# Earlier start of split-precision matmuls on the high halves, and a re-timed schedule for the weight-sum building, accumulating DMAs, partial stores and reloads

A Trainium2 kernel in raw Bass, reviewed for correctness before it was run.

## The reference

~~~python
import numpy as np
import jax
import jax.numpy as jnp
def _softmax(x, axis=-1):
    return jax.nn.softmax(x, axis=axis)
def _gelu(x):
    return jax.nn.gelu(x, approximate=True)
def _silu(x):
    return jax.nn.silu(x)
def _sigmoid(x):
    return jax.nn.sigmoid(x)
def _layernorm(x, axis=-1, eps=1e-05):
    m = jnp.mean(x, axis=axis, keepdims=True)
    v = jnp.var(x, axis=axis, keepdims=True)
    return (x - m) / jnp.sqrt(v + eps)
def _scatter_add(tgt, idx, src, axis=0):
    return tgt.at[idx].add(src)
def _segment_sum(src, seg, n):
    return jax.ops.segment_sum(src, seg, n)
kernel_name = 'mk_cond_resid_d2_seqx_r2_b89433'
def setup_inputs(seed: int=0):
    np.random.seed(seed)
    _w = jnp.asarray
    def _rec_inputs():
        import jax
        import jax.numpy as jnp
        _rk = jax.random.key(seed)
        x = -0.000125 + 0.9999 * jax.random.normal(jax.random.fold_in(_rk, 1), (32, 128, 2048), jnp.float32)
        _lenS = 128 - jax.random.randint(jax.random.fold_in(_rk, 7), (32,), 0, max(1, 128 // 4) + 1, jnp.int32)
        _lenS2 = 128 - jax.random.randint(jax.random.fold_in(_rk, 8), (32,), 0, max(1, 128 // 4) + 1, jnp.int32)
        itok_B_1_7 = jax.random.randint(jax.random.fold_in(_rk, 11), (32,), 1, 8, jnp.int32)
        itok_B_1_14 = jax.random.randint(jax.random.fold_in(_rk, 12), (32,), 1, 15, jnp.int32)
        return (x, itok_B_1_7, itok_B_1_14)
    x, itok_B_1_7, itok_B_1_14 = _rec_inputs()
    def _L0_cond_setup():
        import jax, jax.numpy as jnp
        import numpy as np
        B, S, D_IN, D_OUT = (4, 1024, 2048, 2048)
        N_ADAPTERS, MAX_RANK = (8, 16)
        key = jax.random.key(seed)
        ks = jax.random.split(key, 7)
        x = jax.random.normal(ks[0], (B, S, D_IN), dtype=jnp.float32)
        weight = jax.random.normal(ks[1], (D_OUT, D_IN), dtype=jnp.float32) * (1.0 / np.sqrt(D_IN))
        bias = jax.random.normal(ks[2], (D_OUT,), dtype=jnp.float32) * 0.01
        lora_a_weights = jax.random.normal(ks[3], (N_ADAPTERS, MAX_RANK, D_IN), dtype=jnp.float32) * (1.0 / np.sqrt(D_IN))
        lora_b_weights = jax.random.normal(ks[4], (N_ADAPTERS, D_OUT, MAX_RANK), dtype=jnp.float32) * 0.02
        scaling_factors = jax.random.uniform(ks[5], (N_ADAPTERS,), dtype=jnp.float32, minval=0.5, maxval=2.0)
        adapter_id = jax.random.randint(ks[6], (B,), 0, N_ADAPTERS, dtype=jnp.int64)
        return {'x': x, 'weight': weight, 'bias': bias, 'lora_a_weights': lora_a_weights, 'lora_b_weights': lora_b_weights, 'scaling_factors': scaling_factors, 'adapter_id': adapter_id}
    _L0_cond_all = _L0_cond_setup()
    _L0_cond_in = {k: v for k, v in _L0_cond_all.items() if k in ('weight', 'bias', 'lora_a_weights', 'lora_b_weights', 'scaling_factors')}
    del _L0_cond_all
    def _L1_cond_setup():
        import jax, jax.numpy as jnp
        import numpy as np
        B, S, D_IN = (8, 1024, 2048)
        A, D_OUT = (16, 2048)
        key = jax.random.key(seed)
        k1, k2, k3 = jax.random.split(key, 3)
        x = jax.random.normal(k1, (B, S, D_IN), dtype=jnp.float32)
        weight = jax.random.normal(k2, (A, D_OUT, D_IN), dtype=jnp.float32) * 0.02
        adapter_ids = jax.random.randint(k3, (B,), 0, A, dtype=jnp.int64)
        return {'x': x, 'weight': weight, 'adapter_ids': adapter_ids}
    _L1_cond_all = _L1_cond_setup()
    _L1_cond_in = {k: v for k, v in _L1_cond_all.items() if k in ('weight',)}
    del _L1_cond_all
    return {'x': x, 'itok_B_1_7': itok_B_1_7, 'itok_B_1_14': itok_B_1_14, 'L0_cond_weight': _L0_cond_in['weight'], 'L0_cond_bias': _L0_cond_in['bias'], 'L0_cond_lora_a_weights': _L0_cond_in['lora_a_weights'], 'L0_cond_lora_b_weights': _L0_cond_in['lora_b_weights'], 'L0_cond_scaling_factors': _L0_cond_in['scaling_factors'], 'L1_cond_weight': _L1_cond_in['weight']}
def reference(x, itok_B_1_7, itok_B_1_14, L0_cond_weight, L0_cond_bias, L0_cond_lora_a_weights, L0_cond_lora_b_weights, L0_cond_scaling_factors, L1_cond_weight):
    import jax
    import jax.numpy as jnp
    def _L0_cond_ref(x, weight, bias, lora_a_weights, lora_b_weights, scaling_factors, adapter_id):
        import jax, jax.numpy as jnp
        import numpy as np
        B, S, D_IN, D_OUT = (4, 1024, 2048, 2048)
        N_ADAPTERS, MAX_RANK = (8, 16)
        base = jnp.einsum('bsi,oi->bso', x, weight) + bias
        a_sel = lora_a_weights[adapter_id]
        b_sel = lora_b_weights[adapter_id]
        scale = scaling_factors[adapter_id]
        low = jnp.einsum('bsi,bri->bsr', x, a_sel)
        delta = jnp.einsum('bsr,bor->bso', low, b_sel)
        return base + scale[:, None, None] * delta
    def _L1_cond_ref(x, weight, adapter_ids):
        import jax, jax.numpy as jnp
        import numpy as np
        B, S, D_IN = (8, 1024, 2048)
        A, D_OUT = (16, 2048)
        w = weight[adapter_ids]
        return jnp.einsum('bij,bkj->bik', x, w)
    x = x + _L0_cond_ref(x, L0_cond_weight, L0_cond_bias, L0_cond_lora_a_weights, L0_cond_lora_b_weights, L0_cond_scaling_factors, itok_B_1_7)
    x = x + _L1_cond_ref(x, L1_cond_weight, itok_B_1_14)
    return x
_drawn_inputs = setup_inputs
def setup_inputs(seed=0):
    import zlib
    import numpy as np
    out = dict(_drawn_inputs(seed))
    spreads = {}
    factors = {'L0_cond_bias': 8.0}
    for name, (base, spread) in spreads.items():
        noise = np.random.default_rng([zlib.crc32(name.encode()), seed]).standard_normal(out[name].shape)
        drawn = base * np.exp(spread * noise) if base else spread * noise
        out[name] = jnp.asarray(drawn.astype(out[name].dtype))
    for name, factor in factors.items():
        out[name] = (out[name] * factor).astype(out[name].dtype)
    return out
~~~

## The kernel before

This version passed the check below.

Parts that the change does not touch are left out, as marked.

~~~python
from contextlib import ExitStack
import concourse.bass as bass
from concourse import mybir
F32 = mybir.dt.float32
F32R = mybir.dt.float32r
I32 = mybir.dt.int32
ALU = mybir.AluOpType
P = 128
NB = 32
T = 16
HT = 8
G = 4
NG = 2
NQ = 8
NA = 8
RANK = 16
NW = 16
C1 = 4
PART = (1, 0, 3, 2)
NU = 8
K = 7
NRAW = 8
NS = 6
NOST = 4
IDS = 5 * NB + 3
STEP = 2048.0
WARM = 12
MM = 0.2267
STEP_US = 48 * MM
LEAD = 13.0
XS_AHEAD = 6.0
X_ROLE = {"b11": (0, 0), "b12": (0, 1), "b21": (1, 0), "b22": (1, 1)}
W_ROLE = {"a11": (0, 0), "a12": (0, 1), "a21": (1, 0), "a22": (1, 1)}
X_PLAIN = (("x", 0, 0), ("x", 1, 0), ("x", 0, 0), ("t", 0), ("x", 1, 1), ("x", 1, 1), ("t", 1))
X_ADDED = {2: (0, 1), 3: (1, 1), 4: (0, 1), 6: (1, 0)}
X_SAVED = {2: 0, 3: 1}
W_PLAIN = (("w", 0, 0), ("w", 0, 1), ("s", 0), ("s", 1), ("s", 2), ("s", 3), ("w", 1, 1))
UNIT = (1, 0, -1, 0, 1, 0, 1)
ORDER = [(0, 0), (0, 1), (1, 0), (1, 1)] + [(g, n) for g in range(NG) for n in range(2, K)]
GRP, NUM = zip(*ORDER)
POS = {gn: q for q, gn in enumerate(ORDER)}
SLOT = ({"X": 0, "Y": 1, "Q": 2, "Z": 1}, {"P": 1, "X": 2, "Y": 2, "Q": 0, "Z": 1})
TARGET = (("X", "Y", "Q", "X", "X", "Z", "X"), ("P", "Y", "Q", "X", "X", "Z", "X"))
STORES = {(0, "Y"): 1, (1, "P"): 2, (0, "Z"): 3, (1, "Z"): 4, (0, "X"): 1, (1, "Q"): 2, (1, "Y"): 1, (0, "Q"): 2, (1, "X"): 3}
FREE_BEHIND = {(1, "P"): (0, "Y"), (0, "Q"): (1, "Y"), (1, "Q"): (0, "X"), (0, "Z"): (1, "P"), (1, "Z"): (0, "Z")}
HOME = {"Y": (0, 0), "Z": (0, 1), "X": (1, 0), "Q": (1, 1)}
MADE_OF = ((1, 0), (1, 1), (0, 0), (0, 1))
MADE = ((1, "m1", 0), (2, "m2", 3))
MADE_FROM = 10.0
MADE_EVERY = 12.0
ADD_FROM = 104.0
ADD_EVERY = 6.5
class Eight:
    t = ("b11", "b21", "b11", "b21", "b12", "b22", "b12", "b22")
    w = ("a11", "a12", "a21", "a22", "a11", "a12", "a21", "a22")
    blk = (None, 0, None, 2, None, 1, None, 3)
    new_t = (0, 1, 4, 5)
    fresh = (0, 2, 4, 6)
    turn = (0, 2, 4, 6)
    first = (1, 3, 5, 7)
    last = {0: 1, 2: 3, 1: 5, 3: 7}
    x_need = ("b11", "b21", "b12", "b22")
    x_done = (("b11", 0), ("b21", 1), ("b12", 4), ("b22", 5))
    w_need = ("a11", "a12", "a21", "a22")
    w_done = (("a11", 4), ("a12", 5), ("a21", 6), ("a22", 7))
class Seven:
    t = ("b11", "b21", "b11", "b11", "b12", "b22", "b21")
    w = ("a11", "a12", "a11", "a21", "a11", "a12", "a22")
    blk = (0, 0, 1, 3, 3, 1, 2)
    new_t = (0, 1, 2, 3, 4, 5, 6)
    fresh = (0, 1, 3)
    turn = (0, 1, 2, 3, 4, 5, 6)
    first = (0, 2, 3, 6)
# ... lines 74 to 78 left out
PLAIN = (0,)
FORM = [Eight if q in PLAIN else Seven for q in range(NG * K)]
STEPS = [(q, i) for q in range(NG * K) for i in range(len(FORM[q].t))]
NSTEP = len(STEPS)
BEGIN = [STEPS.index((q, 0)) for q in range(NG * K)]
TILES = [(role, h) for role in FORM[POS[0, 2]].w_need for h in range(2)]
# ... lines 85 to 113 left out
SETS, X_SLOT, X_STEP, PRIOR_EV, PRIOR_X = place_steps()
# ... lines 115 to 121 left out
XS, X_FREED = place_tiles([f.x_need for f in FORM], [f.x_done for f in FORM])
WS, W_FREED = place_tiles([f.w_need for f in FORM], [f.w_done for f in FORM])
# ... lines 124 to 153 left out
        return (12 if b[4] == 0 else 6) * MM
    return {"W": 12 * MM, "LA": 2.1, "LB": 0.24}[b[0]]
def program(nc, xt, x1, a0, w0, w1, bt, bias, ids, scal, eye, out):
    blocks = plan_blocks()
    at = {b: n for n, b in enumerate(blocks)}
    ts, te, now = [], [], 0.0
    for b in blocks:
        ts.append(now)
        now += cost_of(b)
        te.append(now)
    end1 = te[at["W", NSTEP - 1, 3]]
    def t_of(s):
        if s < 0:
            return s * STEP_US
        return ts[at["W", s, 0]] if s < NSTEP else end1 + (s - NSTEP) * STEP_US
    def ev_key(s, ot):
        return te[at["W", s, ot if s == NSTEP - 1 else 3]] + 0.4 + 0.1 * ot
    def made_key(p):
        return MADE_FROM + MADE_EVERY * p
    def s_slot(b):
        return (3 * b[3] + b[4]) % NS
    def yadd_key(q, ot):
        key = te[at["LB", q, ot]] + 0.3
        if q == 0 and ot >= HT:
            key = max(key, end1 + (7.4 if ot < 12 else 17.0) + 0.2 * ot)
        return key
    def first_free(n):
        if n < 4:
            return max(s for s in range(NSTEP) if X_SLOT[s] == n // 2)
        return max(w for w in range(2 * NSTEP) if w % 3 == n - 4) // 2
    splits = []
    for s, (q, i) in enumerate(STEPS):
        for h in range(2):
            key = t_of(s) + (24 * h - 48) * MM + (3.2 if FORM[q] is Seven and (i, h) == (4, 0) else 0.25)
            splits.append((key - (6.0 if s == 0 else 0.0), "W", (s, h)))
        if X_STEP[s] == s:
            for c in range(2):
                splits.append((t_of(s - 1) + 0.2 + 1.6 * c - (6.0 if s == 0 else 0.0), "T", (s, c)))
    weights = [b for b in blocks if b[0] == "S"]
    for n, b in enumerate(weights):
        if n >= NS:
            m = n - NS
# ... lines 196 to 199 left out
        key = end1 + 0.2 + 1.5 * (n - 2) if 2 <= n < NS else free + 0.2
        splits.append((max(key, ts[at[b]] - LEAD), "S", b[1:]))
    for q in range(NQ):
        for b in range(G):
# ... lines 204 to 223 left out
    splits.sort(key=lambda t: (t[0], t[1], t[2]))
    number = {(kind, *index): n for n, (_, kind, index) in enumerate(splits)}
    split_key = {(kind, *index): key for key, kind, index in splits}
    def lo_key(*what):
        return split_key[what] + 1.2
    loads = []
    for q in range(NG * K):
        n = NUM[q]
        for role in X_ROLE:
            for c in range(2):
                if q == 0:
                    key = -30.0 + {"b11": 1.5, "b21": 6.0, "b12": 16.0, "b22": 18.0}[role] + 1.2 * c
                else:
                    key = lo_key("T", X_FREED[q][role][1], c) + 1.5
                loads.append((key, "x", (q, role, c)))
                if n in X_SAVED:
                    loads.append((key + 22.0, "xsave", (q, role, c)))
        for role in W_ROLE:
            for h in range(2):
                if q == 0:
                    key = -30.0 + {"a11": 1.0, "a12": 4.0, "a21": 10.0, "a22": 13.0}[role] + 1.2 * h
                else:
                    key = lo_key("W", W_FREED[q][role][1], h) + 1.5
                loads.append((key, "w", (q, role, h)))
    for p in range(8):
        for i in range(4):
            loads.append((made_key(p) - 12.0 + 0.1 * i, "made", (p, i)))
        for n in range(2):
            loads.append((made_key(p) + 3.0 + 3.0 * n, "keep", (p, n)))
            loads.append((ADD_FROM - 30.0 + 4.0 * (8 * n + p), "base", (n + 1, p)))
    tile_no = [None] * NRAW
    free_at = []
    for role in ("a21", "a11", "a12", "a22"):
        for h in range(2):
            step = BEGIN[-1] + dict(FORM[-1].w_done)[role]
            free_at.append((WS[NG * K - 1][role] * 2 + h, lo_key("W", step, h) + 1.0, ("W", step, h)))
    free_at = {k: (key, what) for k, key, what in free_at}
    raw_user = {k: what for k, (_, what) in free_at.items()}
    free_at = {k: key for k, (key, _) in free_at.items()}
    raw_of, raw_prior, raw_fill, fills = {}, {}, {}, [0] * NRAW
    for key, kind, index in splits:
        if kind not in ("S", "BS"):
            continue
        what = (kind, *index)
        k = min(free_at, key=lambda i: free_at[i])
        raw_of[what], raw_prior[what] = k, raw_user[k]
        fills[k] += 32 if kind == "BS" else 16
        raw_fill[what] = fills[k]
        loads.append((free_at[k], "raw", what))
        raw_user[k], free_at[k] = what, key + 1.5
    adds, sums = [], []
    for q in range(NG * K):
        n, s0 = NUM[q], BEGIN[q]
        for role in ("a11", "a22"):
            for h in range(2):
# ... lines 279 to 284 left out
        if n in X_ADDED:
            for role in X_ROLE:
                for c in range(2):
                    adds.append((lo_key("T", X_FREED[q][role][1], c) + 10.5, "acc", (q, role, c)))
        if FORM[q] is Eight:
            continue
        for h in range(2):
            adds.append((t_of(s0 - 2 + h) + 0.3, "s1", (q, h)))
            adds.append((t_of(s0 + h) + 0.3, "s2", (q, h)))
            adds.append((t_of(s0 + 2) + 0.3 + 2.5 * h, "s4", (q, h)))
            adds.append((t_of(s0 + 3) + 0.3 + 2.5 * h, "s3", (q, h)))
        for c in range(2):
            sums.append((t_of(s0 - 1) + 6.0 + 0.1 * c, "t3", (q, c)))
            sums.append((t_of(s0 - 1) + 8.3 if c == 0 else t_of(s0) + 6.5, "t2", (q, c)))
            sums.append((t_of(s0) + 8.0 + 0.1 * c, "t4", (q, c)))
            sums.append((t_of(s0 + 1) + 8.0 + 0.1 * c, "t1", (q, c)))
    for g in range(NG):
        q3 = POS[g, 3]
        z_at = {0: (q3, 3), 1: (q3 + 1, 2), 3: (q3 + 1, 3), 2: (q3 + 1, 4)}
        if FORM[q3] is Eight:
            z_at = {0: (q3, 4), 2: (q3, 6), 1: (q3, 7), 3: (q3 + 1, 2)}
        w_at = {0: (q3 + 2, 2), 2: (q3 + 2, 3), 3: (q3 + 2, 4), 1: (q3 + 3, 2)}
        for blk in range(4):
            for oh in range(2):
                for name, (q, i) in (("z", z_at[blk]), ("w", w_at[blk])):
                    sums.append((t_of(BEGIN[q] + i) + 8.3 + 0.1 * oh, name, (g, blk, oh)))
    for p in range(8):
        for n in range(2):
            adds.append((made_key(p) + 3.0 * n, MADE[n][1], (p,)))
        for n in range(1, 4):
            adds.append((ADD_FROM + ADD_EVERY * (8 * (n - 1) + p), "more", (n, p)))
    for key, kind, index in splits:
        if kind == "S" and index[2] // 2 == PART[index[1]]:
            adds.append((key - 1.0, "eye", index))
    adds.sort(key=lambda t: (t[0], t[1], t[2]))
    pool_no, count = {}, 0
    for _, kind, index in adds:
        if kind not in ("acc", "more"):
            count += 1
            pool_no[(kind, *index)] = count
    sums.sort()
    sum_no = {(kind, *index): i + 1 for i, (_, kind, index) in enumerate(sums)}
    fast, slow = [], []
    for s, (q, i) in enumerate(STEPS):
        if evicts(s):
            for ot in range(4):
                (fast if NUM[q] in (0, 2) and i in FORM[q].first else slow).append((ev_key(s, ot), s, ot))
    fast.sort()
    slow.sort()
    ev_no = {(s, ot): i + 1 for rows in (fast, slow) for i, (_, s, ot) in enumerate(rows)}
    by_copy = {(s, ot) for _, s, ot in fast}
    def out_no(q, kc, b):
        return (q * C1 + kc) * G + b
    for g in range(NG):
        for name, n in (("Y", 1), ("Z", 5), ("X", 6), ("Q", 4)):
            for blk in range(4):
                key = ev_key(last_step(POS[g, n], blk), 3) + 1.2
                if name == "Q":
                    key = max(k for k, kind, index in sums if kind == "w" and index[:2] == (g, blk)) + 3.0
                if name == "Z":
                    key = t_of(BEGIN[POS[g, 6]]) + (3.0 + 5.0 * blk if g == 0 else 1.5 * (0, 2, 3, 1)[blk] - 7.0)
                if (g, name) == (0, "X") and blk:
                    key += 10.0
                loads.append((key, "store", (g, name, blk)))
    for blk in range(4):
        loads.append((ev_key(last_step(POS[1, 0], blk), 3) + 6.0, "store", (1, "P", blk)))
        loads.append((t_of(BEGIN[POS[0, 6]] + 4) + 11.0 * blk, "back", (blk,)))
    la_key = ev_key(last_step(NG * K - 2, 2), 3) + 6.0
    for q in range(NQ):
        if q == 0:
            loads += [(la_key + kh, "la", (0, kh)) for kh in range(2)]
            for b in range(G):
                loads.append((la_key - XS_AHEAD, "xs", (0, 0, b)))
                loads.append((t_of(BEGIN[-1]) - 3.0, "xs", (0, 1, b)))
                loads.append((t_of(BEGIN[-1] + 3) + 5.0, "y", (0, 0, 2, b)))
                loads.append((ev_key(NSTEP - 2, 3) + 7.0, "y", (0, 1, 0, b)))
                loads.append((ev_key(NSTEP - 1, 3) + 3.0, "y", (0, 1, 1, b)))
        else:
            begin = ts[at["S", q - 1, 0, 0, 0]]
            first = te[at["LA", q - 1, 0]] + 45.0 if q > 1 else te[at["LA", 0, 0]] + 6.0
            second = te[at["LA", q - 1, 1]] + 30.0 if q > 1 else te[at["LA", 0, 1]] + 6.0
            loads.append((first, "la", (q, 0)))
            loads.append((second, "la", (q, 1)))
            for b in range(G):
                if q > 1:
                    loads.append((ts[at["S", q - 2, 2, 0, 0]] + 2.0 + 10.0 * b, "xs", (q, 0, b)))
                    loads.append((te[at["LA", q, 0]] + 0.5 + 5.0 * b, "xs", (q, 1, b)))
                    loads.append((lo_key("Y", q - 1, 0, b, 2) + 1.0 + 4.0 * b, "y", (q, 0, 2, b)))
                else:
                    loads.append((second + 2.0, "xs", (q, 0, b)))
                    loads.append((te[at["LA", q, 0]] + 0.5, "xs", (q, 1, b)))
                    loads.append((begin + 24.0 + 3.0 * b, "y", (q, 0, 2, b)))
                loads.append((begin + 46.0 + 9.0 * b, "y", (q, 1, 2, b)))
        for kc in range(C1):
            for b in range(G):
                end = te[at["S", q, kc, NU - 1, max(0, b - 1)]]
                loads.append((end + 3.0, "out", (q, kc, b)))
    loads.append((1.0, "const", ()))
    loads.sort(key=lambda t: (t[0], t[1], t[2]))
    with ExitStack() as ctx:
        def sem(name):
            return ctx.enter_context(nc.semaphore(name))
        def sb(name, shape, dt=F32, where=ctx):
            return where.enter_context(nc.sbuf_tensor(name, shape, dt))
# ... lines 389 to 426 left out
        bank = [ctx.enter_context(nc.psum_tensor(f"acc{i}", [P, 512], F32)) for i in range(8)]
# ... lines 428 to 463 left out
        w_sums = nc.dram_tensor("w_sums", (4, 2, 2, 2, P, 1024), F32).ap()
        x_sums = nc.dram_tensor("x_sums", (NG, 2, 2, 2, 2, P, 1024), F32).ap()
        x_part = nc.dram_tensor("x_part", (4, P, 2048), F32).ap()
        y0 = nc.dram_tensor("y0", (NB, 2, P, 1024), F32).ap()
# ... lines 468 to 492 left out
        def w_ready(eng, q, role, h):
            if ("unit", q, role, h) in pool_no:
                eng.wait_ge(s_pool, pool_no["unit", q, role, h])
            else:
                w_loaded(eng, q, role, h)
# ... lines 498 to 501 left out
        def free_slot(eng, g, name, blk):
            if (g, name) in FREE_BEHIND:
                stored(eng, *FREE_BEHIND[g, name], blk)
        def blk_view(slot, blk):
            return acc[:, slot, blk, :].rearrange("p (b m) -> p b m", b=G)
        def tile_view(slot, blk, ot):
            return blk_view(slot, blk)[:, :, P * ot:P * ot + P]
        def made_tile(p, i):
# ... lines 510 to 538 left out
        def acca_of(q, b):
            return la_bank(q)[32 * b:32 * b + 32, P * b:P * b + P]
        def s_bank(kc, b):
            return bank[4 * (kc % 2) + b]
        def x_half(q, kh, b):
# ... lines 544 to 607 left out
        def _(eng):
# ... lines 609 to 614 left out
            def load_x(q, role, c):
                g, n = ORDER[q]
                slot = XS[q][role]
                if q:
                    was, s = X_FREED[q][role]
                    eng.wait_ge(s_lo, number["T", s, c] + 1)
                    x_saved(eng, q - 1, was, c)
                k, j = X_ROLE[role]
# ... lines 623 to 625 left out
                else:
# ... lines 627 to 629 left out
                    src = x_sums[g, i, k, j, c]
                eng.dma_start(x_tile(q, role, c), src).then_inc(s_xb[slot][c], 16)
            def save_x(q, role, c):
                k, j = X_ROLE[role]
# ... lines 634 to 636 left out
            def load_w(q, role, h):
                n = NUM[q]
                if q:
                    eng.wait_ge(s_lo, number["W", W_FREED[q][role][1], h] + 1)
                o, k = W_ROLE[role]
                what = W_PLAIN[n]
# ... lines 643 to 661 left out
            def store_y0(g, name, blk):
                slot = SLOT[g][name]
                if name == "P":
                    for ot in range(4):
                        ev_done(eng, last_step(POS[1, 0], blk), ot)
                    eng.dma_start(x_part[blk], acc[:, slot, blk, :]).then_inc(s_y0[slot][blk], 16)
                    return
                big_o, big_j = HOME[name]
# ... lines 670 to 678 left out
                dst = y0[b0:b0 + G, big_o, :, 512 * o:512 * o + 512].rearrange("b p n -> p b n")
                eng.dma_start(dst, blk_view(slot, blk)).then_inc(s_y0[slot][blk], 16)
            def part_back(blk):
                stored(eng, 0, "Q", blk)
                stored(eng, 1, "P", blk)
                eng.dma_start(acc[:, SLOT[1]["X"], blk, :], x_part[blk]).then_inc(s_back[blk], 16)
            def y0_stored(slot, blks=range(4)):
                for blk in blks:
                    eng.wait_ge(s_y0[slot][blk], 16 * (2, 4, 3)[slot])
            def load_raw(what):
                k, user = raw_of[what], raw_prior[what]
                eng.wait_ge(s_lo, number[user] + 1)
                if what[0] == "BS":
                    _, q, half, two = what
# ... lines 693 to 704 left out
            for key, kind, index in loads:
# ... lines 706 to 748 left out
                elif kind == "y":
                    q, half, part, b = index
                    cols = slice(0, 1024) if part == 2 else slice(512 * part, 512 * part + 512)
                    if q:
                        for p in (0, 1) if (q, half) == (1, 1) else (2,):
                            eng.wait_ge(s_lo, number["Y", q - 1, half, b, p] + 1)
                    elif b == 0 and half == 0:
                        y0_stored(0)
# ... lines 757 to 766 left out
                elif kind == "out":
# ... lines 768 to 771 left out
                    dst = out[bass.ds(batch, 1), :, PART[kc] * 512:PART[kc] * 512 + 512]
                    eng.dma_start(dst.rearrange("a p n -> (a p) n"), ost[:, i % NOST, :]).then_inc(s_out[i % NOST], 16)
                else:
                    eng.dma_start(scal_s[:], scal).then_inc(s_const, 16)
# ... lines 776 to 779 left out
        def _(eng):
# ... lines 781 to 787 left out
            for key, kind, index in adds:
# ... lines 789 to 821 left out
                elif kind == "s2":
                    q, h = index
                    beside(eng, BEGIN[q] - 1 + h)
                    eng.wait_ge(s_lo, number["W", BEGIN[q], h] + 1)
                    eng.wait_ge(s_pool, pool_no["s1", q, h])
                    s1, a11 = w_tile(q, "a21", h), w_tile(q, "a11", h)
                    ins = eng.tensor_tensor(a11, s1, a11, ALU.subtract)
                elif kind == "s4":
                    q, h = index
                    beside(eng, BEGIN[q] + 1)
                    eng.wait_ge(s_lo, number["W", BEGIN[q] + 1, h] + 1)
                    eng.wait_ge(s_pool, pool_no["s2", q, h])
                    s2, a12 = w_tile(q, "a11", h), w_tile(q, "a12", h)
                    ins = eng.tensor_tensor(a12, a12, s2, ALU.subtract)
                elif kind == "s3":
                    q, h = index
                    beside(eng, BEGIN[q] + 2)
                    eng.wait_ge(s_lo, number["W", BEGIN[q] + 2, h] + 1)
                    eng.wait_ge(s_pool, pool_no["s4", q, h])
                    s2, a22 = w_tile(q, "a11", h), w_tile(q, "a22", h)
# ... lines 842 to 859 left out
        def _(eng):
# ... lines 861 to 864 left out
            for key, what, n, index in scalar_tasks:
                if what == "ev1":
                    q, kc, b = index
                    if n >= NOST:
                        eng.wait_ge(s_out[n % NOST], 16 * (n // NOST))
                    eng.wait_ge(s_mm, at["S", q, kc, NU - 1, max(0, b - 1)] + 1)
                    eng.copy(ost[:, n % NOST, :], s_bank(kc, b)[:]).then_inc(s_ev1, 1)
                    continue
                if what == "ev":
# ... lines 874 to 879 left out
                    eng.wait_ge(s_mm, at["W", s, ot] + 1)
                    eng.copy(tile_view(slot, blk, ot), by_batch(bank_at(s, ot))).then_inc(s_copy, 1)
                    continue
                kind = splits[n][1]
                if kind == "W":
# ... lines 885 to 888 left out
                    else:
                        eng.wait_ge(s_pool, pool_no[("s2", "s1", "s3", "s4")[i - 2], q, h])
                    tile = 2 * s + h - 3
                    if tile >= 0:
# ... lines 893 to 902 left out
                elif kind == "Y":
# ... lines 904 to 911 left out
                    else:
                        eng.wait_ge(s_lo, number["T", NSTEP - 1, 1] + 1)
                elif kind == "BS":
                    q, half, two = index
# ... lines 916 to 924 left out
                    for r in (32, 0):
                        ins = eng.copy(bs[r:r + 32, two, :], src)
                    ins.then_inc(s_hi, 1)
                    continue
                else:
# ... lines 930 to 940 left out
                src, hi, _ = split_views(kind, index)
                eng.copy(hi, src).then_inc(s_hi, 1)
        @block.vector
        def _(eng):
# ... lines 945 to 968 left out
            for key, what, n, index in vector_tasks:
# ... lines 970 to 993 left out
                if what in ("t1", "t2", "t3", "t4"):
# ... lines 995 to 1001 left out
                    elif what == "t2":
                        eng.wait_ge(s_lo, number["T", BEGIN[q], c] + 1)
                        eng.wait_ge(s_sum, sum_no["t3", q, c])
                        x_saved(eng, q, "b11", c)
                        ins = eng.tensor_tensor(b11, b11, b12, ALU.add)
                    elif what == "t4":
                        eng.wait_ge(s_lo, number["T", BEGIN[q] + 1, c] + 1)
                        eng.wait_ge(s_sum, sum_no["t2", q, c])
                        x_saved(eng, q, "b21", c)
                        ins = eng.tensor_tensor(b21, b21, b11, ALU.subtract)
                    else:
                        eng.wait_ge(s_lo, number["T", BEGIN[q] + 2, c] + 1)
                        eng.wait_ge(s_sum, sum_no["t4", q, c])
                        ins = eng.tensor_tensor(b11, b22, b11, ALU.subtract)
# ... lines 1016 to 1101 left out
                kind = splits[n][1]
                eng.wait_ge(s_hi, n + 1)
                if kind == "BS":
                    _, two = index[1:]
                    src = raw[0:2 * RANK, raw_of[(kind,) + index], :]
                    eng.tensor_tensor(bs[64:96, two, :], src, bs[0:32, two, :], ALU.subtract).then_inc(s_lo, 1)
                    continue
                src, hi, lo = split_views(kind, index)
                eng.tensor_tensor(lo, src, hi, ALU.subtract).then_inc(s_lo, 1)
        @block.tensor
        def _(eng):
            eng.wait_ge(s_ones, 2)
            eng.wait_ge(s_key, 2)
            for side in range(2):
                c = (NB + 1) * side
                eng.matmul(acca[0:NB, c:c + NB], ones, near[:, side, :], start=True, stop=True)
                ins = eng.matmul(acca[0:NB, c + NB:c + NB + 1], near[:, side, :], ones[:, 0:1], start=True, stop=True)
            ins.then_inc(s_count, 1)
            eng.wait_ge(s_hi, 1)
            for i in range(WARM):
                eng.matmul(bank_at(0, 0)[:], tx[:, X_SLOT[0], 0, 0:P], tx[:, X_SLOT[0], 0, 0:512], start=True, stop=True)
            for blk in blocks:
                if blk[0] == "W":
                    _, s, ot = blk
                    if blk == ("W", 0, 1):
                        eng.wait_ge(s_key, 9)
                        eng.matmul(acca[0:1, 128:128 + NB], index_col, put, start=True, stop=True)
                        eng.matmul(acca[0:1, 128 + NB:128 + 2 * NB], id14_col, put, start=True, stop=True)\
                            .then_inc(s_put, 1)
                        eng.wait_ge(s_key, 10)
                        eng.matmul(order_at[:, 0:NB], wide, put, start=True, stop=True).then_inc(s_put, 1)
                    if blk == ("W", 1, 2):
                        eng.wait_ge(s_order, 2)
                    if blk == ("W", NSTEP - 8, 0):
                        eng.wait_ge(s_order, 4)
                        differ = load_flags(eng, 3, 1)
                    q, i = STEPS[s]
                    if ot == 0 and X_STEP[s] == s:
                        for c in range(2):
                            eng.wait_ge(s_lo, number["T", s, c] + 1)
                    if ot % 2 == 0:
                        eng.wait_ge(s_lo, number["W", s, ot // 2] + 1)
                    if PRIOR_EV[s] is not None:
                        ev_done(eng, PRIOR_EV[s], ot)
                    if (s, ot) == (NSTEP - 4, 3):
                        eng.wait_ge(s_low, 2)
                    k, c = (2 * s + ot // 2) % 3, ot % 2
                    dst = bank_at(s, ot)[:]
                    fresh = i in FORM[q].fresh
                    for kt in range(4):
                        col = 512 * c + P * ((kt - c) % 4)
                        wh, wl = ws1[:, k, 0, col:col + P], ws1[:, k, 1, col:col + P]
                        xh, xl = (tx[:, X_SLOT[s], v, 512 * kt:512 * kt + 512] for v in range(2))
                        eng.matmul(dst, wh, xh, start=fresh and kt == 0, stop=False, skip_group_check=True)
                        eng.matmul(dst, wh, xl, start=False, stop=False, skip_group_check=True)
                        ins = eng.matmul(dst, wl, xh, start=False, stop=(kt == 3), skip_group_check=True)
                    ins.then_inc(s_mm, 1)
                elif blk[0] == "LA":
                    _, q, kh = blk
                    eng.wait_ge(s_la[kh], 16 * G * (q + 1))
                    eng.wait_ge(s_xs[kh], 16 * G * (q + 1))
                    if q == 0 and kh == 0:
                        ev_done(eng, NSTEP - 6, 3)
                        eng.wait_ge(s_mask, 3)
                    elif q == 1 and kh == 0:
                        ev_done(eng, NSTEP - 1, 3)
                    elif kh == 0:
                        eng.wait_ge(s_ev1, out_no(q - 2, 3, 3) + 1)
                    for t in range(HT):
                        for b in range(G):
                            ins = eng.matmul(acca_of(q, b), la_s[:, kh, b, 32 * t:32 * t + 32],
                                             x_half(q, kh, b)[:, P * t:P * t + P],
                                             start=(kh == 0 and t == 0), stop=(kh == 1 and t == HT - 1),
                                             tile_position=(0, 32 * b), skip_group_check=True)
                    ins.then_inc(s_mm, 1)
                elif blk[0] == "LB":
                    _, q, ot = blk
                    half = ot // HT
                    dst = bank[lb_bank(q, ot)]
                    if ot == 0:
                        eng.wait_ge(s_low, 2 * q + 2)
                    if ot % HT == 0:
                        eng.wait_ge(s_lo, max(number["BS", q, half, two] for two in range(2)) + 1)
                    earlier = [o for o in range(HT * half, ot) if lb_bank(q, o) == lb_bank(q, ot)]
                    if earlier:
                        eng.wait_ge(s_ya, T * q + earlier[-1] + 1)
# ... lines 1188 to 1191 left out
                    for two in range(2):
                        cols = slice(2 * P * two, 2 * P * two + 2 * P)
                        ins = eng.matmul(dst[:, cols], bs[0:96, two, P * (ot % HT):P * (ot % HT) + P],
                                         lows[0:96, cols], start=True, stop=True, skip_group_check=True)
                    ins.then_inc(s_mm, 1)
                else:
                    _, q, kc, u, j = blk
                    lanes = ((0, 1), (2,), (3,))[j]
                    if u == 0:
                        for b in lanes:
                            if kc == 0:
                                if q:
                                    eng.wait_ge(s_ev1, out_no(q - 1, 2, b) + 1)
                                else:
                                    eng.wait_ge(s_ya, 4 + b + 1)
                            elif kc == 1:
                                if b == 3 and q + 1 < NQ:
                                    eng.wait_ge(s_low, 2 * q + 4)
                                elif q:
                                    eng.wait_ge(s_ev1, out_no(q - 1, 3, b) + 1)
                                else:
                                    eng.wait_ge(s_ya, T)
                            elif q + 1 < NQ:
                                eng.wait_ge(s_ya, T * (q + 1) + (4 if kc == 2 else 12) + b + 1)
                            else:
                                eng.wait_ge(s_ev1, out_no(q, kc - 2, b) + 1)
                    if kc == 0 and u in (0, 4):
                        for b in lanes:
                            part = 0 if q == 0 and u else 2
                            eng.wait_ge(s_lo, number["Y", q, u // 4, b, part] + 1)
                    if q == kc == 0 and u == 6:
                        for b in lanes:
                            eng.wait_ge(s_lo, number["Y", 0, 1, b, 1] + 1)
                    eng.wait_ge(s_lo, number[blk] + 1)
                    n = s_slot(blk)
                    for s2 in range(2):
                        unit = (2 * u + s2 + HT) % T
                        wh, wl = (ws2[:, n, w, 512 * s2:512 * s2 + 512] for w in range(2))
                        if j == 2:
                            slot = differ[q] + (n - 1)
                            wh, wl = (ws2[:, bass.ds(slot, 1), w, 512 * s2:512 * s2 + 512]
                                      .rearrange("p a n -> p (a n)") for w in range(2))
                        for b in lanes:
                            dst = s_bank(kc, b)[:]
                            yh, yl = (ops[:, unit, w, P * b:P * b + P] for w in range(2))
                            begin, end = u == 0 and s2 == 0, u == NU - 1 and s2 == 1
                            eng.matmul(dst, yh, wh, start=begin, stop=False)
                            eng.matmul(dst, yh, wl, start=False, stop=False)
                            ins = eng.matmul(dst, yl, wh, start=False, stop=end)
                    ins.then_inc(s_mm, 1)
def kernel(x, itok_B_1_7, itok_B_1_14, L0_cond_weight, L0_cond_bias, L0_cond_lora_a_weights,
           L0_cond_lora_b_weights, L0_cond_scaling_factors, L1_cond_weight):
    import numpy as np
    import concourse.bacc as bacc
    from concourse.bass_utils import run_bass_kernel_spmd as run
    c = np.ascontiguousarray
    x = np.asarray(x)
    at = np.arange(NB)
    quad, lane, id14 = at // G, at % G, np.asarray(itok_B_1_14)
    places = np.where(lane < 2, 2 * quad + lane, NB // 2 + 2 * quad + lane - 2)
    a_t = np.asarray(L0_cond_lora_a_weights).reshape(NA, RANK, 2, HT, P).transpose(0, 2, 4, 3, 1)
    a0 = np.zeros((NA, 2, 2, P, HT, 2 * RANK), np.float32)
    a0[:, 0, :, :, :, :RANK] = a_t
    a0[:, 1, :, :, :, RANK:] = a_t
    x_p = x.reshape(2, 4, G, P, 4, 2, 2, P)
    w_p = np.asarray(L0_cond_weight).reshape(4, 2, 2, P, 4, 4, P).transpose(0, 4, 1, 6, 2, 5, 3)
    w_p = np.stack([np.roll(w_p[:, :, :, :, s], -s, axis=4) for s in range(2)], axis=4)
    arrays = {
        "xt": c(x.reshape(NB, P, 2, HT, P).transpose(0, 2, 4, 3, 1)).reshape(NB, 2, P, HT * P),
        "x1": c(x_p.transpose(0, 4, 1, 5, 7, 6, 2, 3)).reshape(2, 4, 4, 2, P, 1024),
        "a0": a0.reshape(NA, 2, 2, P, HT * 2 * RANK),
        "w0": c(w_p).reshape(4, 4, 2, P, 1024),
        "w1": c(np.asarray(L1_cond_weight).reshape(NW, C1, 512, NU, 2, P).transpose(0, 1, 3, 5, 4, 2))
        .reshape(NW, C1, NU, P, 1024),
        "bt": c(np.asarray(L0_cond_lora_b_weights).transpose(0, 2, 1)),
        "bias": c(np.asarray(L0_cond_bias).reshape(T, P).T),
        "ids": c(np.hstack([np.tile(id14, (NB, 1)), id14[:, None], np.tile(at, (NB, 1)), at[:, None],
                            np.asarray(itok_B_1_7)[:, None], at[:, None] < at, STEP * (at[:, None] > at),
                            np.tile(places, (NB, 1))]).astype(np.int32)),
        "scal": c(np.broadcast_to(np.concatenate([np.asarray(L0_cond_scaling_factors), np.arange(NA)])
                                  .astype(np.float32), (P, 2 * NA))),
        "eye": np.tile(np.eye(P, dtype=np.float32), (1, 2)),
    }
    nc = bacc.Bacc("TRN2", target_bir_lowering=False, num_devices=1, dynamic_dma_scratch_size=1024)
    aps = {name: nc.dram_tensor(name, a.shape, mybir.dt.from_np(a.dtype), kind="ExternalInput").ap()
           for name, a in arrays.items()}
    o = nc.dram_tensor("out", (NB, P, T * P), F32, kind="ExternalOutput").ap()
# ... lines 1279 to 1282 left out
~~~

## The change

The tensor engine used to wait until both the high and the low half of an operand were ready. It now starts each block on the high×high products after `s_hi` and waits for `s_lo` only before the products that read a low half. The products inside a block are reordered to give the vector engine that slack. The schedule keys of the `made`, `keep`, `base` and `more` steps, of the group-0 `X` stores and of the `back` reloads are spread out, so that DMA and GpSimd work lands where it is needed and not in a burst. The warm-up is shortened by two matmuls.

~~~diff
--- before.py
+++ after.py
@@ -23,9 +23,9 @@
 NS = 6
 NOST = 4
 IDS = 5 * NB + 3
 STEP = 2048.0
-WARM = 12
+WARM = 10
 MM = 0.2267
 STEP_US = 48 * MM
 LEAD = 13.0
 XS_AHEAD = 6.0
@@ -45,12 +45,11 @@
 FREE_BEHIND = {(1, "P"): (0, "Y"), (0, "Q"): (1, "Y"), (1, "Q"): (0, "X"), (0, "Z"): (1, "P"), (1, "Z"): (0, "Z")}
 HOME = {"Y": (0, 0), "Z": (0, 1), "X": (1, 0), "Q": (1, 1)}
 MADE_OF = ((1, 0), (1, 1), (0, 0), (0, 1))
 MADE = ((1, "m1", 0), (2, "m2", 3))
-MADE_FROM = 10.0
-MADE_EVERY = 12.0
-ADD_FROM = 104.0
-ADD_EVERY = 6.5
+MADE_AT = (10.0, 22.0, 34.0, 46.0, 58.0, 70.0, 130.0, 146.0)
+ADD_FROM = (116.0, 196.0, 396.0)
+ADD_EVERY = (10.0, 10.0, 8.0)
 class Eight:
     t = ("b11", "b21", "b11", "b21", "b12", "b22", "b12", "b22")
     w = ("a11", "a12", "a21", "a22", "a11", "a12", "a21", "a22")
     blk = (None, 0, None, 2, None, 1, None, 3)
@@ -168,9 +167,11 @@
         return ts[at["W", s, 0]] if s < NSTEP else end1 + (s - NSTEP) * STEP_US
     def ev_key(s, ot):
         return te[at["W", s, ot if s == NSTEP - 1 else 3]] + 0.4 + 0.1 * ot
     def made_key(p):
-        return MADE_FROM + MADE_EVERY * p
+        return MADE_AT[p]
+    def add_key(n, p):
+        return ADD_FROM[n - 1] + ADD_EVERY[n - 1] * p
     def s_slot(b):
         return (3 * b[3] + b[4]) % NS
     def yadd_key(q, ot):
         key = te[at["LB", q, ot]] + 0.3
@@ -249,9 +250,9 @@
         for i in range(4):
             loads.append((made_key(p) - 12.0 + 0.1 * i, "made", (p, i)))
         for n in range(2):
             loads.append((made_key(p) + 3.0 + 3.0 * n, "keep", (p, n)))
-            loads.append((ADD_FROM - 30.0 + 4.0 * (8 * n + p), "base", (n + 1, p)))
+            loads.append((add_key(n + 1, 0) - 44.0 + 4.0 * p, "base", (n + 1, p)))
     tile_no = [None] * NRAW
     free_at = []
     for role in ("a21", "a11", "a12", "a22"):
         for h in range(2):
@@ -311,9 +312,9 @@
     for p in range(8):
         for n in range(2):
             adds.append((made_key(p) + 3.0 * n, MADE[n][1], (p,)))
         for n in range(1, 4):
-            adds.append((ADD_FROM + ADD_EVERY * (8 * (n - 1) + p), "more", (n, p)))
+            adds.append((add_key(n, p), "more", (n, p)))
     for key, kind, index in splits:
         if kind == "S" and index[2] // 2 == PART[index[1]]:
             adds.append((key - 1.0, "eye", index))
     adds.sort(key=lambda t: (t[0], t[1], t[2]))
@@ -343,13 +344,13 @@
                     key = max(k for k, kind, index in sums if kind == "w" and index[:2] == (g, blk)) + 3.0
                 if name == "Z":
                     key = t_of(BEGIN[POS[g, 6]]) + (3.0 + 5.0 * blk if g == 0 else 1.5 * (0, 2, 3, 1)[blk] - 7.0)
                 if (g, name) == (0, "X") and blk:
-                    key += 10.0
+                    key = t_of(BEGIN[POS[1, 2]]) + {1: 5.0, 3: 16.0, 2: 30.0}[blk]
                 loads.append((key, "store", (g, name, blk)))
     for blk in range(4):
         loads.append((ev_key(last_step(POS[1, 0], blk), 3) + 6.0, "store", (1, "P", blk)))
-        loads.append((t_of(BEGIN[POS[0, 6]] + 4) + 11.0 * blk, "back", (blk,)))
+        loads.append((t_of(BEGIN[POS[1, 3]] + (-1, 1, 5, 2)[blk]), "back", (blk,)))
     la_key = ev_key(last_step(NG * K - 2, 2), 3) + 6.0
     for q in range(NQ):
         if q == 0:
             loads += [(la_key + kh, "la", (0, kh)) for kh in range(2)]
@@ -1136,26 +1137,37 @@
                         eng.wait_ge(s_order, 4)
                         differ = load_flags(eng, 3, 1)
                     q, i = STEPS[s]
                     if ot == 0 and X_STEP[s] == s:
-                        for c in range(2):
-                            eng.wait_ge(s_lo, number["T", s, c] + 1)
+                        eng.wait_ge(s_hi, number["T", s, 0] + 1)
                     if ot % 2 == 0:
-                        eng.wait_ge(s_lo, number["W", s, ot // 2] + 1)
+                        eng.wait_ge(s_hi, number["W", s, ot // 2] + 1)
                     if PRIOR_EV[s] is not None:
                         ev_done(eng, PRIOR_EV[s], ot)
                     if (s, ot) == (NSTEP - 4, 3):
                         eng.wait_ge(s_low, 2)
                     k, c = (2 * s + ot // 2) % 3, ot % 2
                     dst = bank_at(s, ot)[:]
                     fresh = i in FORM[q].fresh
-                    for kt in range(4):
+                    opens = ot == 0 and X_STEP[s] == s
+                    if opens:
+                        order_of = [(0, 0, 0), (1, 0, 0), (0, 0, 1), (1, 0, 1), (0, 1, 0), (1, 1, 0),
+                                    (2, 0, 0), (3, 0, 0), (2, 1, 0), (3, 1, 0), (2, 0, 1), (3, 0, 1)]
+                    else:
+                        order_of = [(kt, v, w) for v, w in ((0, 0), (0, 1), (1, 0)) for kt in range(4)]
+                    for i, (kt, v, w) in enumerate(order_of):
+                        if opens and i == 2:
+                            eng.wait_ge(s_lo, number["T", s, 0] + 1)
+                        if ot % 2 == 0 and i == (4 if opens else 8):
+                            eng.wait_ge(s_lo, number["W", s, ot // 2] + 1)
+                        if opens and i == 6:
+                            eng.wait_ge(s_hi, number["T", s, 1] + 1)
+                        if opens and i == 10:
+                            eng.wait_ge(s_lo, number["T", s, 1] + 1)
                         col = 512 * c + P * ((kt - c) % 4)
-                        wh, wl = ws1[:, k, 0, col:col + P], ws1[:, k, 1, col:col + P]
-                        xh, xl = (tx[:, X_SLOT[s], v, 512 * kt:512 * kt + 512] for v in range(2))
-                        eng.matmul(dst, wh, xh, start=fresh and kt == 0, stop=False, skip_group_check=True)
-                        eng.matmul(dst, wh, xl, start=False, stop=False, skip_group_check=True)
-                        ins = eng.matmul(dst, wl, xh, start=False, stop=(kt == 3), skip_group_check=True)
+                        ins = eng.matmul(dst, ws1[:, k, v, col:col + P],
+                                         tx[:, X_SLOT[s], w, 512 * kt:512 * kt + 512],
+                                         start=fresh and i == 0, stop=i == 11, skip_group_check=True)
                     ins.then_inc(s_mm, 1)
                 elif blk[0] == "LA":
                     _, q, kh = blk
                     eng.wait_ge(s_la[kh], 16 * G * (q + 1))
@@ -1214,31 +1226,37 @@
                             elif q + 1 < NQ:
                                 eng.wait_ge(s_ya, T * (q + 1) + (4 if kc == 2 else 12) + b + 1)
                             else:
                                 eng.wait_ge(s_ev1, out_no(q, kc - 2, b) + 1)
+                    y_parts = []
                     if kc == 0 and u in (0, 4):
-                        for b in lanes:
-                            part = 0 if q == 0 and u else 2
-                            eng.wait_ge(s_lo, number["Y", q, u // 4, b, part] + 1)
+                        y_parts += [number["Y", q, u // 4, b, 0 if q == 0 and u else 2] + 1 for b in lanes]
                     if q == kc == 0 and u == 6:
-                        for b in lanes:
-                            eng.wait_ge(s_lo, number["Y", 0, 1, b, 1] + 1)
-                    eng.wait_ge(s_lo, number[blk] + 1)
+                        y_parts += [number["Y", 0, 1, b, 1] + 1 for b in lanes]
+                    for n in y_parts:
+                        eng.wait_ge(s_hi, n)
+                    eng.wait_ge(s_hi, number[blk] + 1)
                     n = s_slot(blk)
-                    for s2 in range(2):
-                        unit = (2 * u + s2 + HT) % T
-                        wh, wl = (ws2[:, n, w, 512 * s2:512 * s2 + 512] for w in range(2))
-                        if j == 2:
-                            slot = differ[q] + (n - 1)
-                            wh, wl = (ws2[:, bass.ds(slot, 1), w, 512 * s2:512 * s2 + 512]
-                                      .rearrange("p a n -> p (a n)") for w in range(2))
-                        for b in lanes:
-                            dst = s_bank(kc, b)[:]
-                            yh, yl = (ops[:, unit, w, P * b:P * b + P] for w in range(2))
-                            begin, end = u == 0 and s2 == 0, u == NU - 1 and s2 == 1
-                            eng.matmul(dst, yh, wh, start=begin, stop=False)
-                            eng.matmul(dst, yh, wl, start=False, stop=False)
-                            ins = eng.matmul(dst, yl, wh, start=False, stop=end)
+                    if j == 2:
+                        slot = differ[q] + (n - 1)
+                    w_lo_first = bool(y_parts) and number[blk] + 1 < max(y_parts)
+                    for i, (v, w) in enumerate(((0, 0), (0, 1), (1, 0)) if w_lo_first or not y_parts else
+                                               ((0, 0), (1, 0), (0, 1))):
+                        if w:
+                            eng.wait_ge(s_lo, number[blk] + 1)
+                        if v:
+                            for m in y_parts:
+                                eng.wait_ge(s_lo, m)
+                        for s2 in range(2):
+                            unit = (2 * u + s2 + HT) % T
+                            part = ws2[:, n, w, 512 * s2:512 * s2 + 512]
+                            if j == 2:
+                                part = ws2[:, bass.ds(slot, 1), w, 512 * s2:512 * s2 + 512]\
+                                    .rearrange("p a n -> p (a n)")
+                            for b in lanes:
+                                ins = eng.matmul(s_bank(kc, b)[:], ops[:, unit, v, P * b:P * b + P], part,
+                                                 start=u == 0 and s2 == 0 and i == 0,
+                                                 stop=u == NU - 1 and s2 == 1 and i == 2)
                     ins.then_inc(s_mm, 1)
 def kernel(x, itok_B_1_7, itok_B_1_14, L0_cond_weight, L0_cond_bias, L0_cond_lora_a_weights,
            L0_cond_lora_b_weights, L0_cond_scaling_factors, L1_cond_weight):
     import numpy as np
~~~

## The check

The check is the build for the chip, then a run in the instruction-level simulator with its race detector on. The run must end, and the outputs must be finite and agree with the reference within bounds. The ways it can end:

A. it passes
B. a data race: two accesses to the same memory (SBUF, PSUM or DRAM) that nothing orders, a PSUM bank conflict among them
C. a semaphore race: a wait that different increments can meet, or an increment or clear that is not ordered with a wait and can change what the wait sees
D. deadlock or hang: instructions wait on each other for ever, whether the build finds the cycle, the simulator stops, or the run times out
E. NaN or inf turns up in an output or on the way
F. wrong values: finite, but they differ from the reference by more than the check allows
G. a read of memory that was never written or still holds another tile's data, or an access out of bounds
H. the build refuses the kernel: no space, an operand or instruction that the hardware rules do not allow, or a check of the builder such as low-precision accumulation
I. the chip stops the program with an error

## The review, before the run

**W blocks, operand readiness.** An opening block waits on `s_hi` for T chunk 0 and for W, then runs (0,0,0) and (1,0,0).
- Index 2 waits `s_lo` of T chunk 0, before the x-low products of kt 0 and 1.
- Index 4 waits `s_lo` of W, before the first weight-low product.
- Index 6 waits `s_hi` of T chunk 1, before kt 2 and 3.
- Index 10 waits `s_lo` of T chunk 1, before their x-low products.

By the host layout of `x1`, chunk c holds kt 2c and 2c+1, so these waits match. Other blocks run four high×high, four high×x-low, then weight-low from index 8, where even `ot` waits. X-low is already covered by the opening block. The inner `i` shadows the step index only after `fresh` was computed.

**Accumulation flags.** At most one start (`fresh and i == 0`) and exactly one stop (`i == 11`) per W block. In S, start needs `u == 0`, `s2 == 0`, `i == 0`, which is the first matmul into each lane's bank. The Trainium skill's PSUM page says a first-matmul flag clears the whole bank's bits, and no second start follows within a group.

**Reuse of ws1, tx, ws2 and ops.** The scalar engine overwrites a high half after an `s_mm` wait. Each block still meets its `s_lo` wait before its last matmul increments `s_mm`. That increment therefore still implies the vector engine has finished reading the old high half. PE and vector reading the same high half together is harmless.

**PSUM banks.** The new risk is a bank release that used to be implied by waiting on the vector engine's `s_lo`.
- W blocks keep the explicit `ev_done(eng, PRIOR_EV[s], ot)`. Some evictions are scalar copies.
- S kc 0: `s_ya` 5+b for q = 0, else `s_ev1`.
- S kc 1: `s_ya` T, `s_low` 2q+4, or `s_ev1`.
- S kc 2 and 3: `s_ya` T(q+1)+4+b+1 or T(q+1)+12+b+1, or `s_ev1` for the last q.

All of these precede the first start.

**S order.** `(0,1)` waits for W-low and `(1,0)` for every Y-low in `y_parts`, whichever order is chosen. `n` is reassigned to the slot after its use as a wait value. `differ[q] + (n-1)` is unchanged in meaning.

**Semaphores.** `s_hi` is raised by the scalar engine only, in split order, so a count names one prefix of splits.

**back and X stores.** Steps take about 10.9 µs, so BEGIN[9] ≈ 697 and BEGIN[10] ≈ 773.
- `X` stores at 702, 713 and 727 (blocks 1, 3, 2) precede the (1,"Q") evictions at about 729, 740 and 773, which `free_slot` guards.
- Reloads at 762, 784, 827 and 795 precede the first q = 10 evictions at about 784, 806, 849 and 816.
- `stored(0,"Q")` and `stored(1,"P")` refer to stores earlier in the same queue.

**Weight sums, the least trusted place.** m1(6) and m1(7) (130, 146) now fall between `more(1,p)` (116 to 186) in the GpSimd queue.
- `keep(6,0)` at 133 precedes `more(1,6)` at 176, and `keep(7,0)` at 149 precedes `more(1,7)` at 186. Per-tile waits are safe.
- A wait for all keeps at `more(1,0)` would deadlock.
- `base(1,6)` at 96 now precedes `keep(6,0)`. That is safe only if base copies an input block, which its use for both sums suggests.
- `made(6)` at 118 now follows `keep(5)`. A keep semaphore per buffer parity stays exact; one shared across p would be ambiguous, because the skill's DMA page says completions are not FIFO.
- Deadlines hold: sum 1 is issued by 186 and loaded from about 338, sum 2 by 266 against 414, sum 3 by 452 against 490.
- Made tiles must avoid accumulator slot 1, written from about 98. Slot 2 holds eight tiles and stays free until about 250.

The unseen wait code is unchanged, and the new keys keep every visible dependency earlier than its user.

A 0.66, B 0.08, C 0.05, D 0.13, E 0.01, F 0.03, G 0.02, H 0.01, I 0.01

Forecast: A

## The result

The version passed the check. It also gave the right result on a Trainium2 chip.

## Which parts matter

Each of these was run through the same check:

- the change without its part at lines 27 to 27 (from `WARM = 12`) of the kernel before: passed the check
- the change without its part at lines 351 to 1143 (from `loads.append((t_of(BEGIN[POS[0, 6]] + 4) + 11.0 * blk, "back", (blk,))`) of the kernel before: passed the check
- the change without its part at lines 1151 to 1240 (from `for kt in range(4):`) of the kernel before: failed with a data race ("RaceCondition: Single-core race (core 0) / READ(tx) without proper synchronization with prior op WRITE(tx) which is DVE instruction #11, but this READ is only synchronized with DVE instructions through #2. / Prior Instruction I-15768 : DVE TensorTensor wait:S[s_hi]>=1 out=[dt.float32r@tx_set+6144:[[8192, 128], [1, 1024]]] in=[dt.float32@xb_set:[[8192, 128], [1, 1024]], dt.float32r@tx_set+4096:[[8192, 128], [1, 1024]]] op=AluOpType.subtract  update:S[s_lo]++1")

## Why

**W blocks, low halves of x.** The operand waits at the entry of a W block now ask only for `s_hi`. Order against the vector engine, which writes the low halves, comes from waits placed inside the loop.

In an opening block, `order_of` first uses x-low at index 2, for kt 0 and 1, behind `eng.wait_ge(s_lo, number["T", s, 0] + 1)`. The x-low products of kt 2 and 3 sit at indices 10 and 11, behind the wait for chunk 1. Later blocks on the same x slot need no further wait, since the tensor engine has already passed these.

The run without the part from line 1151 decides this. It keeps the `s_hi` entry waits but has the old loop, whose second matmul reads `xl`. It fails on a read of `tx` against a vector write at `tx_set+6144`. With 8192 elements per partition and 2048 per half, that is slot 1, low half, first 1024 elements. Those are exactly kt 0 and 1, so the message also confirms how chunks map to kt.

**The opposite half-revert.** The run without the part from line 351 to 1143 restores the old `back` key and both `s_lo` entry waits, and keeps the new loop. It passed: there the inner waits are redundant. The early entry is safe only together with the inner waits.

**Low halves of weights, and x chunk 1.** Weight-low products start at index 4 (opening) or index 8 (other blocks), where the `i == (4 if opens else 8)` wait stands for even `ot`. The odd `ot` follows in order. The products of kt 2 and 3 begin at index 6, behind `s_hi` for chunk 1. One index later on any of these waits would leave a read unordered (not run).

**Reuse.** Every `s_lo` wait stands before the matmul that carries `ins.then_inc(s_mm, 1)`. A reader of `s_mm` therefore still learns that the vector engine is done with the high half.

**Accumulation.** The start flag is `fresh and i == 0`, at most once per block. The old `fresh and kt == 0` in the new order would fire three times. By the Trainium skill's PSUM page each would clear the bank's bits, so earlier products would be overwritten (not run). `fresh` is computed before the loop reuses `i`. In S, `u == 0 and s2 == 0 and i == 0` gives one start per lane's bank for each `q` and `kc`.

**S blocks.** `if w:` waits for the weight's low half and `if v:` for every entry of `y_parts`, in whichever order `w_lo_first` picks. `n` serves as a wait value before it becomes the slot. No failing run isolates these waits: the failing run also restored the old S code, which waits on `s_lo` throughout.

**PSUM release.** The tensor engine can now reach a bank earlier, but `ev_done(eng, PRIOR_EV[s], ot)` and the S waits on `s_ya`, `s_low` and `s_ev1` still precede the first start.

**Re-timed schedule.** The `m1`/`m2` steps of p = 6 and 7 (130 to 149) now fall among `more(1, p)` (116 to 186). Numbers such as `pool_no[(kind, *index)] = count` come from the sorted list, so increments and waits move together. `keep(6, 0)` at 133 and `keep(7, 0)` at 149 precede `more(1, 6)` at 176 and `more(1, 7)` at 186. The waits themselves are in lines left out. Only the full pass and the passing partial runs show that they hold. The old `back` key also passed, together with the old entry waits, so nothing run shows that re-timing to be needed for correctness; `WARM = 10` is not needed for it.

## On a chip

The pass in the simulator left open whether the chip's own timing and PSUM state agree: the Trainium skill's PSUM page says the written-bits stay as the previous kernel left them, so an accumulation cannot count on cleared bits; those in the printed code open with a start flag. The stated chip run gave the right result. Nothing shown tells whether the change made the kernel faster.

## The review in hindsight

The forecast was right. The step that decided it was placing each inner wait against the first product that reads the half it guards: "Index 2 waits `s_lo` of T chunk 0, before the x-low products of kt 0 and 1." The run with the old loop failed on precisely that read of `tx`, and the printed write range bears out the review's mapping of chunk c to kt 2c and 2c+1.

The argument that `s_mm` still implies the vector engine's reads are finished was another necessary step, since the entry waits no longer imply it.

The review gave its least trust to the interleaved weight sums and tested them with numbers: `keep(6,0)` at 133 against `more(1,6)` at 176. The full version passed with that interleaving. No run isolates it, and the waits lie in omitted lines, so the remaining doubt there was reasonable.

## What to carry to other kernels

When a wait for a whole operand is split into an early wait for one half and later waits for the other, list the products in their new order and put each wait before the first product that reads what it guards. Treat the weakened entry wait and the new inner waits as one change: here the weakened wait alone was a data race. When products are reordered, check again that a start flag fires once per accumulation, and that the final increment still comes after every wait that others rely on through it.
